# A change to a kernel

A Trainium2 kernel in raw Bass. Each change is traced through the code before it is run; then its result is given, and at the end why.

## The inputs

From the reference program:

~~~python
kernel_name = 'mk_gnn_resnorm_d4_gnn_r8_aa80c3'
~~~

The reference program's inputs, by name, type and shape:

~~~text
x: float32 [256, 768]
src: int32 [4352]
dst: int32 [4352]
edge_type_3: int32 [4352]
edge_type_34: int32 [4352]
L0_gnn_query_embs: float32 [8, 64, 768]
L0_gnn_W_rel1: float32 [3, 768, 768]
L0_gnn_W_root1: float32 [768, 768]
L0_gnn_b1: float32 [768]
L0_gnn_W_rel2: float32 [3, 768, 768]
L0_gnn_W_root2: float32 [768, 768]
L0_gnn_b2: float32 [768]
L0_gnn_Wg: float32 [768, 1536]
L0_gnn_bg: float32 [768]
L0_gnn_Wq: float32 [768, 1536]
L0_gnn_bq: float32 [768]
L1_gnn_W: float32 [768, 768]
L1_gnn_b: float32 [768]
L2_gnn_W1: float32 [3, 768, 768]
L2_gnn_q1: float32 [768, 4]
L2_gnn_k1: float32 [768, 4]
L2_gnn_b1: float32 [768]
L2_gnn_W2: float32 [3, 768, 768]
L2_gnn_q2: float32 [768, 1]
L2_gnn_k2: float32 [768, 1]
L2_gnn_b2: float32 [768]
L3_gnn_W_rel: float32 [34, 768, 768]
L3_gnn_W_root: float32 [768, 768]
L3_gnn_b_rgcn: float32 [768]
L3_gnn_W_gcn: float32 [768, 768]
L3_gnn_b_gcn: float32 [768]
~~~

## The kernel

This version passes the check below. Parts that the changes do not touch are left out, as marked.

~~~python
from contextlib import ExitStack
from itertools import product
import concourse.bass as bass
from concourse import mybir
P = 128
F32 = mybir.dt.float32
F32R = mybir.dt.float32r
BF16 = mybir.dt.bfloat16
I32 = mybir.dt.int32
ALU = mybir.AluOpType
ACT = mybir.ActivationFunctionType
AX = mybir.AxisListType
NODES, FEAT, EDGES = 256, 768, 4352
NT = NODES // P
KC = FEAT // P
EC = EDGES // P
HALF = FEAT // 2
# ... lines 18 to 33 left out
R3, R34 = 3, 34
# ... lines 35 to 37 left out
THIRD = FEAT // 3
# ... lines 39 to 41 left out
EHALF = EC // 2
def build(nc, A):
    with ExitStack() as ctx:
        def sb(name, shape, dt=F32):
            return ctx.enter_context(nc.sbuf_tensor(name, shape, dt))
        def sem(name):
            return ctx.enter_context(nc.semaphore(name))
        PS = ctx.enter_context(nc.psum_tensor("PS", [P, 8, 512], F32))
        at_w = (nc.sbuf_base + 63) // 64 * 64
        W = [sb(f"W{i}", [P, KC, FEAT]) for i in range(2)]
        WR = [nc.alloc_sbuf_tensor_at(f"WR{i}", [P, KC, FEAT], F32R, offset=at_w + i * KC * FEAT * 4) for i in range(2)]
        xN, xT = sb("xN", [P, NT, FEAT]), sb("xT", [P, KC, NODES])
        xTR = nc.alloc_sbuf_tensor_at("xTR", [P, KC, NODES], F32R, offset=at_w + (2 * KC + NT) * FEAT * 4)
        at_h = (nc.sbuf_base + 63) // 64 * 64
        hN, hT = sb("hN", [P, NT, FEAT]), sb("hT", [P, KC, NODES])
        biasN = sb("biasN", [P, 6, FEAT])
# ... lines 58 to 63 stand in the diff
        def put(name, shape, dt, at):
            return nc.alloc_sbuf_tensor_at(name, shape, dt, offset=base + int(at * 1024))
        MT = [put(f"MT{i}", [P, KC, NODES], F32, 6 * i) for i in range(2)]
        CNT = put("CNT", [P, R3, NT, NODES], F32, 12)
        NRM = put("NRM", [P, R3, NT, NODES], F32, 18)
        arena = put("arena", [P, 14848], F32, 41)
        selmem = put("selmem", [P, 3072], F32, 99)
        ident, ones = sb("ident", [P, P]), sb("ones", [P, P])
        iota1, iotab = sb("iota1", [P, NODES]), sb("iotab", [P, NODES], BF16)
        relid = sb("relid", [P, R34])
        keys = sb("keys", [P, 4, EC], I32)
        keyf = sb("keyf", [P, 4, EC])
        ekey = sb("ekey", [P, 2, EC])
# ... lines 77 to 86 left out
        def view(t, at, n, dt=F32):
            v = t[:, at:at + n]
            return v if dt == F32 else v.bitcast(dt)
        QH = [put(f"QH{h}", [P, UNITS, GATE_B, THIRD], F32R, 24 + 24 * h) for h in range(2)]
# ... lines 91 to 97 left out
        qT = [MT[0], MT[1]]
        def tiles3(bank):
            return PS[:, bank:bank + 3, :].rearrange("p b n -> p (b n)").rearrange("p (t q f) -> p t q f", t=NT, q=3)
# ... lines 101 to 106 left out
        E = [put(f"E{i}", [P, EC, NODES], BF16, 72 + 17 * i)[:] for i in range(2)]
# ... lines 108 to 115 left out
        WT = [[put(f"WT{x}{b}", [P, KC, THIRD], F32R, 12 + 12 * b + 6 * i) for b in range(2)] for i, x in enumerate(("hi", "lo"))]
# ... lines 117 to 127 left out
        WS = [[put(f"W{x}{q}", [P, KC, HALF], F32R, 41 + 18 * q + 9 * i) for q in range(3)] for i, x in enumerate(("hi", "lo"))]
        MS = [[put(f"M{x}{b}", [P, KC, NODES], F32R, (95 if b else 0) + 6 * i) for b in range(2)] for i, x in enumerate(("hi", "lo"))]
        XS = [nc.alloc_sbuf_tensor_at(f"X{x}", [P, NT, FEAT], F32R, offset=at_h + 6144 * i) for i, x in enumerate(("hi", "lo"))]
# ... lines 131 to 137 left out
        PROW = put("PROW", [P, EC, P], BF16, 72)
        PCOL = put("PCOL", [P, EC, COLS34], BF16, 80.5)
        PVAL = put("PVAL", [P, EC, COLS34, 2], BF16, 100)
        RELT = nc.alloc_sbuf_tensor_at("RELT", [R34, EDGES], BF16, offset=at_h + 3584)
        KS = sb("KS", [P, 2 * R34, 2])
        t34f = sb("t34f", [P, 3, EC])
# ... lines 144 to 148 left out
        key_ready, rc_step = sem("key_ready"), sem("rc_step")
        slot_tabb = nc.dram_tensor("slot_tabb", (R34 * NODES,), BF16).ap()
        S1L = put("S1L", [P, EC, NODES], BF16, 24)
        A34 = [CNT[:, i] for i in range(2)]
        N34 = [NRM[:, i] for i in range(2)]
        keys_in, x_in, bg_in, small_in, out_done = (sem(n) for n in ("keys_in", "x_in", "bg_in", "small_in", "out_done"))
        q_in = [sem("q_in0"), sem("q_in1")]
        first_in = [sem("first_in0"), sem("first_in1")]
        w_in = [sem("w_in0"), sem("w_in1")]
        rel_w_in = [[sem(f"rel_w_in{j}{q}") for q in range(2)] for j in range(2)]
# ... lines 159 to 164 stand in the diff
        cnt_summed, cnt_copied = sem("cnt_summed"), sem("cnt_copied")
        deg_spread, nrm_ready = sem("deg_spread"), sem("nrm_ready")
        ai_ready, deg_summed, dinv_sd, dinv_ready = sem("ai_ready"), sem("deg_summed"), sem("dinv_sd"), sem("dinv_ready")
        agg_done, mt_copied = sem("agg_done"), sem("mt_copied")
        q_done, qg_hi, qg_ready = sem("q_done"), sem("qg_hi"), sem("qg_ready")
        relu_done = sem("relu_done")
        hg_hi, hg_ready, hg_copied = sem("hg_hi"), sem("hg_ready"), sem("hg_copied")
        sums_done, attn_done, prod_done, red_done = sem("sums_done"), sem("attn_done"), sem("prod_done"), sem("red_done")
        pool_prod = sem("pool_prod")
        qi_copied, qi_turned, qiT_copied, tanh_done = sem("qi_copied"), sem("qi_turned"), sem("qiT_copied"), sem("tanh_done")
# ... lines 175 to 206 left out
        WgT, WqT = A["WgT"], A["WqT"]
        gate_w = [WgT[0:FEAT], WqT[0:FEAT], WqT[FEAT:]]
        stream = [WgT[FEAT:], A["W_root1"]] + [A["W_rel1"][r] for r in range(R3)] + gate_w
        stream += [A["W_root2"]] + [A["W_rel2"][r] for r in range(R3)] + gate_w
        stream += [A["L1_W"]] + [A["W1"][r] for r in range(R3)] + [A["W2"][r] for r in range(R3)] + [A["L3_root"]]
# ... lines 212 to 215 left out
        def _(sp):
            for i, n in enumerate(("src", "dst", "t3", "t34")):
                sp.dma_start(keys[:, i, :], A[n].rearrange("(p c) -> p c", c=EC)).then_inc(keys_in, 16)
            def queries(g, u, h):
                for j in range(4):
                    sp.dma_start(QD[h][HQ * j:HQ * j + HQ, :], A["qU"][u, HQ * h:HQ * h + HQ]).then_inc(qd_in[h], 16)
            for m, w in enumerate(stream):
                if m in (6, 13):
                    g = m // 13
                    if g == 0:
                        sp.wait_ge(slot_found, EC)
# ... lines 227 to 237 left out
                if m < 2:
                    sp.dma_start(qT[m][:], turned(A["qT"])[:, :, m * NODES:(m + 1) * NODES]).then_inc(q_in[m], 16)
                elif m in (3, 4, 5, 6):
                    sp.wait_ge(wr_used, 3 * (m - 2))
                    sp.sem_inc(w_used, 1)
                else:
                    sp.wait_ge(w_used, m - 1)
                if m == 0:
                    for q in range(3):
                        cols = slice(q * THIRD, (q + 1) * THIRD)
                        sp.dma_start(W[0][:, :, cols], turned(w)[:, :, cols]).then_inc(w_in[0] if q == 2 else first_in[q], 16)
                else:
                    sp.dma_start(W[m % 2][:], turned(w)).then_inc(w_in[m % 2], 16)
            for n in range(2 * R34):
                r, q = divmod(n, 2)
                if n < 4:
                    if q == 0:
                        sp.wait_ge(w_used, FIRST34 - 1 + r)
# ... lines 256 to 258 left out
                sp.dma_start(W[(FIRST34 + r) % 2][:, :, cols], turned(A["L3_rel"][r])[:, :, cols]).then_inc(rel_w_in[r % 2][q], 16)
            m = FIRST34 + R34
            sp.wait_ge(w_lo, 2 * R34 - 2)
            sp.dma_start(W[m % 2][:], turned(A["L3_gcn"])).then_inc(w_in[m % 2], 16)
            for t in range(NT):
                sp.wait_ge(ln_done, 2 * 3 + t + 1)
                sp.dma_start(A["out"][t * P:(t + 1) * P, :], xN[:, t, :]).then_inc(out_done, 16)
            sp.wait_ge(out_done, 16 * NT)
        @block.gpsimd
        def _(pool):
            steps = [0]
            def then(ins):
                steps[0] += 1
                ins.then_inc(pool_step, 1)
                pool.wait_ge(pool_step, steps[0])
# ... lines 274 to 280 stand in the diff
                                allow_small_or_imprecise_dtypes=True))
            then(nc.gpsimd.memset(onesb[:], 1.0))
            then(nc.gpsimd.memset(ones[:], 1.0))
            then(nc.gpsimd.affine_select(out=UT[:], in_=ones[:], compare_op=ALU.is_gt, fill=0.0, base=0,
                                         pattern=[[1, P]], channel_multiplier=-1))
            then(nc.gpsimd.memset(RED, 0.0))
            for j in range(4):
                v = RED[HQ * j:HQ * j + HQ]
                then(nc.gpsimd.affine_select(out=v, in_=v, compare_op=ALU.not_equal, fill=1.0, base=j,
                                             pattern=[[4, QUADS], [-1, BN]], channel_multiplier=0))
# ... lines 291 to 296 stand in the diff
            def third_lo_first(w):
                part = third_turned(WR[(1 + w // 3) % 2], w % 3)
                pool.wait_ge(wr_hi, w + 1)
                nc.gpsimd.tensor_tensor(part, third_turned(W[(1 + w // 3) % 2], w % 3), WH[(w + 1) % 3][:].bitcast(F32),
                                        ALU.subtract).then_inc(wr_ready, 1)
            third_lo_first(0)
            third_lo_first(1)
            pool.wait_ge(cnt_summed, R3)
            pool.dma_start(RELT[:], A["t34"].partition_broadcast(R34)).then_inc(rel_in, 16)
            third_lo_first(2)
            for i, n in enumerate(("b1", "b2", "bq")):
                pool.dma_start(biasT[:, i, :], A[n].rearrange("(t p) -> p t", t=KC), allow_slow_non_contiguous=True).then_inc(relu_bias_in, 16)
            for t, n in ((qk1, "qk1"), (qk2, "qk2")):
                pool.dma_start(t[:], turned(A[n])).then_inc(small_in, 16)
# ... lines 311 to 317 left out
            for i, n in enumerate(("b_gcn", "L1_b", "L2_b1", "L2_b2", "b_rgcn")):
                pool.dma_start(biasN[:, i, :], A[n].partition_broadcast(P)).then_inc(small_in, 16)
            for g in range(2):
                pool.wait_ge(hg_ready, GATE_B * (g + 1))
                pool.dma_start(QH[1][64:P], QH[0][64:P]).then_inc(hg_copied, 16)
                for c in range(2, STEPS, 4):
# ... lines 324 to 329 left out
                    nc.gpsimd.tensor_tensor(PRDP[k % 2], SIGP, QD[h], ALU.mult).then_inc(pool_prod, 1)
            pool.wait_ge(tab_out, 16)
            pool.wait_ge(wt_used, 3 * 2 * R3)
            pool.dma_start(SLB[:], slot_tabb.partition_broadcast(P)).then_inc(slots_in, 16)
        @block.tensor
        def _(pe):
            def weights(m):
                pe.wait_ge(w_in[m % 2], 16 * (m // 2 + 1))
            def keep_busy(count, bank):
                for _ in range(count):
                    pe.matmul(PS[:, bank, 0:NODES], iotab[:, 0:P], iotab[:], start=True, stop=True)
            def natural(bank, T, Wm, first=True, last=True, ready=None, tile_sem=None):
                for t in range(NT):
                    if t and tile_sem:
                        mm.then_inc(tile_sem, 1)
                    for h in range(2):
                        for k in range(KC):
                            if ready and t == h == 0 and k % 2 == 0:
                                ready(k // 2)
                            mm = pe.matmul(PS[:, bank + 2 * t + h, 0:HALF], T[:, k, t * P:(t + 1) * P],
                                           Wm[:, k, h * HALF:(h + 1) * HALF],
                                           start=first and k == 0, stop=last and k == KC - 1, skip_group_check=not first)
                return mm
            def turned_product(bank, T, Wm, first=True, last=True, between=None, ready=None, bank_sem=None):
                for m in range(KC):
                    if between and m:
                        between(m - 1)
                    for k in range(KC):
                        if ready and m == 0 and k % 2 == 0:
                            ready(k // 2)
                        mm = pe.matmul(PS[:, bank + m // 2, (m % 2) * NODES:(m % 2 + 1) * NODES], Wm[:, k, m * P:(m + 1) * P],
                                       T[:, k, :], start=first and k == 0 and m % 2 == 0,
                                       stop=last and k == KC - 1 and m % 2 == 1, skip_group_check=True)
# ... lines 363 to 365 left out
            def look_up_slots(i):
# ... lines 367 to 371 left out
                for c in range(6 * i, min(6 * i + 6, EC)):
                    if i and c % 2 == 0:
                        pe.wait_ge(slot_found, c - 4)
                    mm = pe.matmul(PS[:, 3 + c // 2 % 3, (c % 2) * NODES:(c % 2 + 1) * NODES], RELT[:, c::EC], SLOTB,
# ... lines 376 to 378 left out
            def sort_edges():
                pe.wait_ge(place_ready, 1)
                for c in range(EC):
                    mm = pe.matmul(PS[:, 6, 0:2 * COLS34], PROW[:, c, :], PVAL[:, c].rearrange("p a b -> p (a b)"),
                                   start=c == 0, stop=c == EC - 1)
                mm.then_inc(sort_done, 1)
            def counts(n, e, bank=4, S1=S1):
                pe.wait_ge(e_ready, n + 1)
                pe.wait_ge(cnt_copied, n)
                for s in range(NT):
                    for c in range(EC):
                        mm = pe.matmul(PS[:, bank, s * NODES:(s + 1) * NODES], S1[:, c, s * P:(s + 1) * P], E[e][:, c, :],
                                       start=c == 0, stop=c == EC - 1)
                mm.then_inc(cnt_summed, 1)
            def spread_counts(n, cnt, bank=5):
                pe.wait_ge(cnt_copied, n + 1)
                pe.wait_ge(nrm_ready, n)
                for s in range(NT):
                    mm = pe.matmul(PS[:, bank, 0:NODES], ones[:], cnt[:, s, :], start=s == 0, stop=s == NT - 1)
                mm.then_inc(deg_spread, 1)
            def natural3(T, Wm, bank=0, first=False, last=False, tiles=range(NT), thirds=range(3), ready=None):
                for t in tiles:
                    for q in thirds:
                        at = 3 * t + q
                        out = PS[:, bank + at // 2, (at % 2) * THIRD:(at % 2 + 1) * THIRD]
                        for k in range(KC):
                            if ready and at == 0 and k % 2 == 0:
                                ready(k // 2)
                            mm = pe.matmul(out, T[:, k, t * P:(t + 1) * P], Wm[:, k, q * THIRD:(q + 1) * THIRD],
                                           start=first and k == 0 and at % 2 == 0,
                                           stop=last and k == KC - 1 and at % 2 == 1, skip_group_check=True)
                return mm
# ... lines 411 to 420 left out
            def turn_part(j):
                for t in range(NT):
                    for k in (2 * j, 2 * j + 1):
                        bank, at = (6 + t, k) if k < 4 else (5, 2 * t + k - 4)
                        mm = pe.transpose(PS[:, bank, at * P:(at + 1) * P], hT[:, k, t * P:(t + 1) * P], ident[:])
                return mm
            def to_turned(bank, N, ready=None):
                for t in range(NT):
                    if ready:
                        ready(t)
                    for k in range(KC):
# ... lines 432 to 442 stand in the diff
                for s in range(NT):
                    mm = pe.matmul(PS[:, 6 + h, s * NODES:(s + 1) * NODES], S1[:, c, s * P:(s + 1) * P], E[1][:, c, :],
# ... lines 445 to 464 stand in the diff
                T = (TS[0], xTR if p == 0 else TS[1])
                for q in range(3):
                    w = 3 * p + q
                    pe.wait_ge(wr_ready, w + 1)
                    Wq = (WH[(w + 1) % 3], third_turned(WR[(1 + p) % 2], q))
                    for ks in ((0, 1, 2, 3), (4, 5)) if q == 0 else (range(KC),):
                        for c in range(2):
                            for k in ks:
                                if q == 0 and c == 0 and k % 2 == 0:
                                    if p:
# ... lines 475 to 477 left out
                                for a, b in ((0, 0), (1, 0), (0, 1)):
                                    mm = pe.matmul(PS[:, q, c * NODES:(c + 1) * NODES], Wq[b][:, k, c, :], T[a][:, k, :],
                                                   start=p == 0 and k == 0 and a == b == 0 and c == 0,
                                                   stop=p == R3 and k == KC - 1 and b == 1 and c == 1, skip_group_check=True)
# ... lines 482 to 487 left out
            def split_product(p, after_first=None):
                for q in range(3):
                    w = 3 * p + q
                    pe.wait_ge(wl_ready, w + 1)
                    for ks in ((0, 1, 2, 3), (4, 5)) if q == 0 else (range(KC),):
                        for c in range(2):
                            for k in ks:
# ... lines 495 to 499 left out
                                for a, b in ((0, 0), (1, 0), (0, 1)):
                                    mm = pe.matmul(PS[:, q, c * NODES:(c + 1) * NODES], WL[b][w % 2][:, k, c, :], TS[a][:, k, :],
                                                   start=p == 0 and k == 0 and a == b == 0 and c == 0,
                                                   stop=p == R3 and k == KC - 1 and b == 1 and c == 1, skip_group_check=True)
# ... lines 504 to 506 left out
            for g in range(2):
# ... lines 508 to 518 left out
                for r in range(R3):
# ... lines 520 to 529 left out
                    if n == 0:
                        pe.wait_ge(qg_ready, 8)
                        pe.wait_ge(run_ready, 1)
                        pe.matmul(PS[:, 4, 0:R34], UT[:], RUN.rearrange("p (r c) -> p r c", r=R34)[:, :, EC - 1],
                                  start=True, stop=True).then_inc(offs_done, 1)
                        pe.wait_ge(d1_ready, 1)
                        for c in range(EC):
                            mm = pe.matmul(PS[0:R34, 5, NODES:2 * NODES], OHB[:, :, c], E[1][:, c, :], start=c == 0, stop=c == EC - 1)
                        mm.then_inc(c34_done, 1)
                    if n == 1:
                        pe.wait_ge(bad_ready, 1)
                        pe.matmul(PS[:, 4, 0:1], ones[0:R34, :], bad[0:R34, 0:1], start=True, stop=True).then_inc(bad_summed, 1)
                        pe.wait_ge(ai_ready, 1)
                        for t in range(NT):
                            for s in range(NT):
                                mm = pe.matmul(PS[:, 5, t:t + 1], AI[:, s, t * P:(t + 1) * P], ones[:, 0:1],
# ... lines 546 to 549 left out
                if g:
                    pe.wait_ge(w_used, m0 + 4)
                weights(m0 + 4)
                if g == 0:
                    pe.wait_ge(slot_found, EC)
                natural3(hT, W[(m0 + 4) % 2], bank=3, first=True, last=True,
                         ready=lambda j: pe.wait_ge(relu_done, 3 * g + j + 1)).then_inc(w_used, 1)
# ... lines 557 to 559 left out
                turned_product(0, hT, W[(m0 + 5) % 2], bank_sem=hq_done).then_inc(w_used, 1)
# ... lines 561 to 577 left out
                def reduce(c):
# ... lines 579 to 587 left out
                    for b in range(GATE_B):
                        mm = pe.matmul(PS[32 * b:32 * b + 32, 6 + u % 2, 0:THIRD], RED[:, i % QUADS, :],
# ... lines 590 to 605 left out
                turned_product(3, qiT, W[(m0 + 6) % 2], between=first_part, bank_sem=aq_done,
                               ready=lambda j: pe.wait_ge(qiT_copied, 3 * g + j + 1)).then_inc(w_used, 1)
# ... lines 608 to 620 left out
            for t in range(NT):
                for c in range(R3 * NT):
                    at = t * R3 * NT + c
# ... lines 624 to 630 left out
            natural(4, xT, W[m % 2], ready=x_ready(1), tile_sem=rows_done).then_inc(w_used, 1)
# ... lines 632 to 653 left out
            def queries_keys(l, r, H, qk):
# ... lines 655 to 657 left out
                for t in range(NT):
                    at = (t * R3 + r) * 2 * H
# ... lines 660 to 663 left out
            def rows(n, bank, after_second=None):
                for q in range(3):
# ... lines 666 to 669 left out
                    for t in range(NT):
                        at = 3 * t + q
# ... lines 672 to 682 left out
            for l, (H, qk) in enumerate(((HEADS1, qk1), (1, qk2))):
# ... lines 684 to 709 left out
                def weighted_sum(u):
# ... lines 711 to 715 left out
                    for part in range(FEAT // H // width):
                        at = h * (FEAT // H) + part * width
                        bank = u % 2 if l == 0 else 2 * t + part
# ... lines 719 to 746 left out
            natural(0, xT, W[m % 2], ready=x_ready(2)).then_inc(w_used, 1)
# ... lines 748 to 792 left out
            def scatter(w, last=False):
# ... lines 794 to 798 left out
                for t in range(NT):
                    for part in range(2):
                        mm = pe.matmul(PS[:, 2 * t + q, 0:HALF], CT[j][:, t * P:(t + 1) * P],
                                       YS[part][s % 2][:], start=False, stop=w >= 2 * R34 - 2 and part == 1,
                                       skip_group_check=True)
                return mm.then_inc(enc_done if last else scat_done, 1)
            overflow = pe.value_load(flag[0:1, 0:1])
            with pe.If(overflow < 1):
# ... lines 807 to 826 left out
                scatter(2 * R34 - 1, last=True)
            with pe.Else():
                pe.wait_ge(s1_ready, 1)
                counts(R3, 1, S1=S1L)
                spread_counts(R3, A34[0])
                def relation(r, j, nxt=True, last=False):
                    if nxt:
                        counts(r + (R3 + 1), j % 2, S1=S1L)
# ... lines 835 to 841 left out
                    mm = natural(0, MT[j], W[(FIRST34 + j) % 2], first=False, last=last)
                    mm.then_inc(rel_done, 1)
                    pe.wait_ge(rel_done, r + 3)
                    pe.sem_inc(w_lo, 2)
                pe.sem_inc(rel_done, 2)
# ... lines 847 to 850 left out
                relation(R34 - 1, 1, nxt=False, last=True)
                pe.wait_ge(rel_done, R34 + 2)
                pe.sem_inc(enc_done, 1)
# ... lines 854 to 860 left out
            pe.wait_ge(w_in[m % 2], 16 * (FIRST34 // 2 + 1))
            natural(4, hT, W[m % 2], ready=h_ready, tile_sem=rows_done).then_inc(w_used, 1)
            gcn_aggregate(2)
        @block.scalar
        def _(act):
            def turned_out(bank):
                return PS[:, bank:bank + 3, :].rearrange("p b (k n) -> p (b k) n", k=2)
            def counts_copy(n, cnt, bank=4):
                act.wait_ge(cnt_summed, n + 1)
                nc.scalar.copy(cnt, PS[:, bank, :].rearrange("p (s n) -> p s n", s=NT)).then_inc(cnt_copied, 1)
            def mt_copy(n, buf):
                for j in range(3):
                    act.wait_ge(agg_done, n * 3 + (j + 1))
                    nc.scalar.copy(MT[buf][:, 2 * j:2 * j + 2, :], PS[:, 6 + j % 2, :].rearrange("p (k n) -> p k n", k=2)
                                   ).then_inc(mt_copied, 1)
            def third_hi_first(w):
                m = 1 + w // 3
                if w % 3 == 0:
                    act.wait_ge(w_in[m % 2], 16 * (m // 2 + 1))
# ... lines 880 to 891 stand in the diff
                    nc.scalar.copy(query_rows(0, t, j, h), query_sums(t, j, h)).then_inc(qg_hi, 1)
                if t == 0:
                    counts_copy(2, CNT[:, 2], bank=6)
                    act.wait_ge(cnt_summed, R3)
                    third_hi_first(2)
            def third_hi_turned(w):
                m = 8 + w // 3
                if w % 3 == 0:
                    act.wait_ge(w_in[m % 2], 16 * (m // 2 + 1))
                if w >= 2:
                    act.wait_ge(wl_used, w - 1)
                nc.scalar.copy(WL[0][w % 2][:], third_turned(W[m % 2], w % 3)).then_inc(wl_hi, 1)
            for g in range(2):
                if g:
                    for p in range(R3 + 1):
                        for w in range(3 * p + 2, 3 * p + 4):
                            if w < 3 * (R3 + 1):
                                third_hi_turned(w)
                        for j in range(3):
                            if p < R3:
                                act.wait_ge(agg_done, (R3 + p) * 3 + j + 1)
                                nc.scalar.copy(TS[0][:, 2 * j:2 * j + 2, :], PS[:, 6 + j % 2, :].rearrange("p (k n) -> p k n", k=2)
# ... lines 914 to 916 left out
                for r in range(R3 if g == 0 else 0):
                    third_hi_first(3 * r + 3)
                    third_hi_first(3 * r + 4)
# ... lines 920 to 922 left out
                    for j in range(3):
                        act.wait_ge(agg_done, 3 * r + j + 1)
                        nc.scalar.copy(TS[0][:, 2 * j:2 * j + 2, :], PS[:, 6 + j % 2, :].rearrange("p (k n) -> p k n", k=2)
                                       ).then_inc(mt_hi, 1)
                    third_hi_first(3 * r + 5)
                if g == 0:
                    act.wait_ge(relu_bias_in, 48)
                    act.wait_ge(rows_looked, EC // 2)
# ... lines 931 to 939 left out
                act.wait_ge(w_used, 7 * g + 6)
                for b in range(GATE_B):
                    nc.scalar.copy(node_rows(0, b), tiles3(3)[32 * b:32 * b + 32]).then_inc(hg_hi, 1)
                for j in range(3):
                    if j < 2:
                        act.wait_ge(hq_done, 2 * g + j + 1)
                    else:
                        act.wait_ge(w_used, 7 * g + 7)
                    nc.scalar.copy(hqT[:, 2 * j:2 * j + 2, :], PS[:, j, :].rearrange("p (k n) -> p k n", k=2)).then_inc(hq_copied, 1)
# ... lines 949 to 969 left out
                for j in range(3):
# ... lines 971 to 974 left out
                    if g == 0:
                        act.wait_ge(gate_part, j + 1)
                        nc.scalar.copy(TS[0][:, 2 * j:2 * j + 2, :], hT[:, 2 * j:2 * j + 2, :]).then_inc(hs_hi, 1)
# ... lines 978 to 980 left out
            def turn_x(n):
                act.wait_ge(x_turned, n)
                for j in (0, 2):
                    nc.scalar.copy(xT[:, 2 * j:2 * j + 2, :], PS[:, j, :].rearrange("p (k n) -> p k n", k=2)).then_inc(xT_ready, 1)
            def scale_rows(n):
                for t in range(NT):
# ... lines 987 to 990 left out
                    else:
                        act.wait_ge(w_used, 16 if n == 1 else FIRST34 + 1)
# ... lines 993 to 995 left out
            nc.scalar.copy(CN.rearrange("p t c -> p (t c)"), PS[:, 0:3, :].rearrange("p b n -> p (b n)")).then_inc(cn_copied, 1)
            norm_x(1)
            turn_x(1)
            def third_hi(w):
                n, q = divmod(w, 3)
                m = 16 + n
                if q == 0:
                    act.wait_ge(w_in[m % 2], 16 * (m // 2 + 1))
                if w >= 2:
                    act.wait_ge(wt_used, w - 1)
                nc.scalar.copy(WT[0][w % 2][:], W[m % 2][:, :, q * THIRD:(q + 1) * THIRD]).then_inc(wt_hi, 1)
# ... lines 1007 to 1011 left out
            def turned_hi(bank):
                for i in range(3):
                    nc.scalar.copy(TS[0][:, 2 * i:2 * i + 2, :], PS[:, bank + i, :].rearrange("p (k n) -> p k n", k=2)
# ... lines 1015 to 1017 left out
            for l, H in enumerate((HEADS1, 1)):
# ... lines 1019 to 1022 left out
                for r in range(R3):
                    for w in range(9 * l + 3 * r, 9 * l + 3 * r + 3):
                        if w == 9 * l + 8:
                            rows_out(2)
                            act.wait_ge(xr_turned, 9 * l + 8)
                            nc.scalar.copy(XT[:, 2, 2:4, :], PS[:, 7, :].rearrange("p (k n) -> p k n", k=2)).then_inc(xrT_act, 1)
# ... lines 1029 to 1045 left out
                def turned_probs(u):
                    act.wait_ge(p_turned, u + 1)
                    nc.scalar.copy(PT[u % 2], PS[:, 6:8, :].rearrange("p b (c n) -> p (b c) n", c=4)[:, 0:R3 * NT, :]
# ... lines 1049 to 1069 left out
            def weight_hi(w):
# ... lines 1071 to 1076 left out
                nc.scalar.copy(WS[0][w % 3][:], W[(FIRST34 + r) % 2][:, :, q * HALF:(q + 1) * HALF]).then_inc(w_hi, 1)
            def counts_hi(p):
# ... lines 1079 to 1081 left out
                nc.scalar.copy(BB[:], PS[:, 7, :]).then_inc(bb_ready, 1)
            def sums_hi(p, i):
# ... lines 1084 to 1086 left out
                nc.scalar.copy(MS[0][p % 2][:, 2 * i:2 * i + 2, :], PS[:, 6 + i % 2, :].rearrange("p (k n) -> p k n", k=2)
# ... lines 1088 to 1099 left out
            with act.If(overflow < 1):
                nc.scalar.copy(XS[0][:], xN[:]).then_inc(xs_hi, 1)
# ... lines 1102 to 1134 left out
            for j in (0, 2):
                nc.scalar.copy(hT[:, 2 * j:2 * j + 2, :], PS[:, 4 + j, :].rearrange("p (k n) -> p k n", k=2)).then_inc(hT_act, 1)
# ... lines 1137 to 1139 left out
        def _(dve):
            steps = [0]
            def then(ins):
                steps[0] += 1
                ins.then_inc(dve_step, 1)
                dve.wait_ge(dve_step, steps[0])
            V = nc.vector
            def onehot(out, key):
                for c in range(EC):
                    ins = V.tensor_scalar(out[:, c, :], iotab[:], key[:, c:c + 1], None, ALU.is_equal)
                return ins
            then(V.memset(eps[:], 1e-5))
            dve.wait_ge(keys_in, 64)
            then(V.tensor_copy(keyf[:], keys[:]))
            then(V.tensor_scalar(keyf[:, 0:2, :], keyf[:, 0:2, :], 1.0, None, ALU.add))
            dve.wait_ge(consts, 1)
            then(V.scalar_tensor_tensor(out=ekey[:, 0, :], in0=keyf[:, 2, :], scalar=1.5, in1=keyf[:, 1, :], op0=ALU.is_lt, op1=ALU.mult))
            then(V.tensor_scalar(ekey[:, 1, :], keyf[:, 2, :], STEP - 1.0, 1.0, ALU.mult, ALU.add))
            for c in range(EC):
                V.tensor_scalar(S1[:, c, :], iotab[:], keyf[:, 0, c:c + 1], None, ALU.is_equal)
# ... lines 1160 to 1165 stand in the diff
                low, high = (CNT[:, 0], CNT[:, 1]) if h == 0 else (NRM[:, 1], NRM[:, 2])
# ... lines 1167 to 1176 stand in the diff
                then(V.tensor_scalar(RC[:, 0, :], PS[:, 7, n % 2 * NODES:(n % 2 + 1) * NODES], 1.0, None, ALU.max))
                then(V.reciprocal(RC[:, 1, :], RC[:, 0, :]))
                V.tensor_tensor(NRM[:, n], CNT[:, n], RC[:, 1, :].unsqueeze(1).to_broadcast([P, NT, NODES]), ALU.mult
                                ).then_inc(nrm_ready, 1)
            def query_lo(t):
                for j, h in product(range(2), range(2)):
                    dve.wait_ge(qg_hi, 4 * t + 2 * j + h + 1)
                    V.tensor_tensor(query_rows(1, t, j, h), query_sums(t, j, h), query_rows(0, t, j, h).bitcast(F32),
                                    ALU.subtract).then_inc(qg_ready, 1)
            def sums_lo_first(r):
                for j in range(3):
                    dve.wait_ge(mt_hi, 3 * r + j + 1)
                    V.tensor_tensor(TS[1][:, 2 * j:2 * j + 2, :], PS[:, 6 + j % 2, :].rearrange("p (k n) -> p k n", k=2),
                                    TS[0][:, 2 * j:2 * j + 2, :].bitcast(F32), ALU.subtract).then_inc(mt_copied, 1)
# ... lines 1191 to 1194 left out
            V.tensor_tensor(xTR[:], xT[:], TS[0][:].bitcast(F32), ALU.subtract).then_inc(xs1_ready, 1)
            dve.wait_ge(cnt_summed, R3)
            rel = keyf[:, 3, :]
            then(V.tensor_tensor(OH, relid[:].unsqueeze(2).to_broadcast([P, R34, EC]), rel.unsqueeze(1).to_broadcast([P, R34, EC]),
                                 ALU.is_equal))
# ... lines 1200 to 1202 left out
            V.tensor_tensor_scan(RUN, KEEP, OH.rearrange("p r c -> p (r c)"), 0.0, ALU.mult, ALU.add).then_inc(run_ready, 1)
# ... lines 1204 to 1206 left out
            dve.wait_ge(consts, 2)
# ... lines 1208 to 1216 left out
            then(V.tensor_tensor(RV, RV, offs[:].unsqueeze(2).to_broadcast([P, R34, EC]), ALU.add))
            then(V.tensor_tensor(RV, RV, OH, ALU.mult))
# ... lines 1219 to 1222 left out
            then(V.scalar_tensor_tensor(out=t34f[:, 0, :], in0=t34f[:, 1, :], scalar=float(-P), in1=t34f[:, 0, :],
                                        op0=ALU.mult, op1=ALU.add))
            then(V.scalar_tensor_tensor(out=t34f[:, 1, :], in0=rel, scalar=2.0, in1=t34f[:, 1, :], op0=ALU.mult, op1=ALU.add))
# ... lines 1226 to 1229 left out
            then(V.tensor_tensor_scan(INCL, ones[0:R34, 0:1].to_broadcast([R34, NODES]), PRES, 0.0, ALU.mult, ALU.add))
            then(V.tensor_tensor(SLOT1, INCL, PRES, ALU.mult))
# ... lines 1232 to 1236 left out
            V.tensor_scalar(RELT[:], RELT[:], 1.0, pidx1[0:R34, 0:1], ALU.add, ALU.is_equal).then_inc(relt_ready, 1)
            V.tensor_tensor(PROW[:], iota1[:, 0:P].unsqueeze(1).to_broadcast([P, EC, P]),
                            t34f[:, 0, :].unsqueeze(2).to_broadcast([P, EC, P]), ALU.is_equal)
            then(V.tensor_tensor(PCOL[:], iota1[:, 0:COLS34].unsqueeze(1).to_broadcast([P, EC, COLS34]),
                                 t34f[:, 1, :].unsqueeze(2).to_broadcast([P, EC, COLS34]), ALU.is_equal))
# ... lines 1242 to 1246 left out
            for c in range(EC):
                if c % 2 == 0:
                    dve.wait_ge(rows_looked, c // 2 + 1)
                V.tensor_tensor_reduce(E[1][:, c, :], PS[:, 3 + c // 2 % 3, (c % 2) * NODES:(c % 2 + 1) * NODES], E[1][:, c, :],
                                       1.0, 0.0, ALU.mult, ALU.add, t34f[:, 2, c:c + 1]).then_inc(slot_found, 1)
            dve.wait_ge(slot_found, EC)
            V.tensor_tensor(PVAL[:, :, :, 0], PCOL[:], keyf[:, 0, :].unsqueeze(2).to_broadcast([P, EC, COLS34]), ALU.mult)
            V.tensor_tensor(PVAL[:, :, :, 1], PCOL[:], t34f[:, 2, :].unsqueeze(2).to_broadcast([P, EC, COLS34]), ALU.mult
# ... lines 1255 to 1260 left out
            def third_lo_turned(w):
                dve.wait_ge(wl_hi, w + 1)
                V.tensor_tensor(WL[1][w % 2][:], third_turned(W[(8 + w // 3) % 2], w % 3), WL[0][w % 2][:].bitcast(F32),
                                ALU.subtract).then_inc(wl_ready, 1)
                if w % 3 == 2:
                    dve.wait_ge(wl_ready, w + 1)
                    dve.sem_inc(w_used, 1)
            for g in range(2):
                for b in range(GATE_B):
                    dve.wait_ge(hg_hi, GATE_B * g + b + 1)
                    V.tensor_tensor(node_rows(1, b), tiles3(3)[32 * b:32 * b + 32], node_rows(0, b).bitcast(F32),
                                    ALU.subtract).then_inc(hg_ready, 1)
# ... lines 1273 to 1277 left out
                def copy_sum(u):
                    dve.wait_ge(red_done, g * STEPS + UB * (u + 1))
                    V.tensor_copy(qiU[:, u, :], PS[:, 6 + u % 2, 0:THIRD]).then_inc(qi_copied, 1)
                for c in range(STEPS):
# ... lines 1282 to 1291 left out
                    V.tensor_tensor(PRD[k % 4], sig, QD[h], ALU.mult).then_inc(prod_done, 1)
# ... lines 1293 to 1305 left out
                for j in range(3):
# ... lines 1307 to 1309 left out
                    else:
                        dve.wait_ge(w_used, 7 * g + 8)
# ... lines 1312 to 1316 left out
                    if g == 0:
                        dve.wait_ge(hs_hi, j + 1)
                        V.tensor_tensor(TS[1][:, ks, :], hT[:, ks, :], TS[0][:, ks, :].bitcast(F32), ALU.subtract).then_inc(hs_ready, 1)
                rest = PS[:, 5, :].rearrange("p (t f) -> p t f", t=NT)
                if g == 0:
# ... lines 1322 to 1325 left out
                    V.tensor_copy(hN[:, :, 512:FEAT], rest).then_inc(hN_ready, 1)
# ... lines 1327 to 1336 left out
                if g == 0:
                    for p in range(R3 + 1):
# ... lines 1339 to 1341 left out
                        for j in range(3):
                            if p < R3:
                                dve.wait_ge(mt_hi, 3 * (R3 + p) + j + 1)
                                V.tensor_tensor(TS[1][:, 2 * j:2 * j + 2, :], PS[:, 6 + j % 2, :].rearrange("p (k n) -> p k n", k=2),
                                                TS[0][:, 2 * j:2 * j + 2, :].bitcast(F32), ALU.subtract).then_inc(mt_copied, 1)
# ... lines 1347 to 1352 left out
            def normalise(n):
# ... lines 1354 to 1358 left out
                for t in range(NT):
                    V.tensor_scalar(xN[:, t, :], xN[:, t, :], mv[:, t, 0:1], rstd[:, t:t + 1], ALU.subtract, ALU.mult).then_inc(ln_done, 1)
# ... lines 1361 to 1377 left out
            def third_lo(w):
                n, q = divmod(w, 3)
                dve.wait_ge(wt_hi, w + 1)
                V.tensor_tensor(WT[1][w % 2][:], W[n % 2][:, :, q * THIRD:(q + 1) * THIRD], WT[0][w % 2][:].bitcast(F32),
                                ALU.subtract).then_inc(wt_ready, 1)
                if q == 2:
                    dve.wait_ge(wt_ready, w + 1)
                    dve.sem_inc(w_used, 1)
            def rows_lo_turned(l):
                for i in range(3):
                    dve.wait_ge(ts_hi, 3 * l + i + 1)
                    V.tensor_tensor(TS[1][:, 2 * i:2 * i + 2, :], PS[:, 4 * l + i, :].rearrange("p (k n) -> p k n", k=2),
                                    TS[0][:, 2 * i:2 * i + 2, :].bitcast(F32), ALU.subtract).then_inc(ts_ready, 1)
# ... lines 1391 to 1394 left out
            V.tensor_scalar(NM, CN, 0.5, MASKED, ALU.is_lt, ALU.mult).then_inc(cn_ready, 1)
            dve.wait_ge(cn_ready, 1)
            u0 = 0
            for l, (H, bias) in enumerate(((HEADS1, 2), (1, 3))):
# ... lines 1399 to 1417 left out
                V.tensor_scalar(qkN[:, :, :, 0:2 * H], PS[:, 3, 0:NT * R3 * 2 * H].rearrange("p (t r h) -> p t r h", t=NT, r=R3),
                                -1.0, None, ALU.mult).then_inc(qkn_copied, 1)
# ... lines 1420 to 1426 left out
                def head_out(u):
# ... lines 1428 to 1430 left out
                    V.scalar_tensor_tensor(out=hN[:, t, cols], in0=PS[:, u % 2, 0:FEAT // H], scalar=zinv[:, u:u + 1],
                                           in1=biasN[:, bias, cols], op0=ALU.mult, op1=ALU.add).then_inc(evicted, 1)
# ... lines 1433 to 1469 left out
            def weight_lo(w):
# ... lines 1471 to 1474 left out
                V.tensor_tensor(WS[1][w % 3][:], W[(FIRST34 + r) % 2][:, :, q * HALF:(q + 1) * HALF], WS[0][w % 3][:].bitcast(F32),
                                ALU.subtract).then_inc(w_lo, 1)
# ... lines 1477 to 1495 left out
            def sums_lo(p, i):
                dve.wait_ge(ms_hi, 3 * p + i + 1)
                V.tensor_tensor(MS[1][p % 2][:, 2 * i:2 * i + 2, :], PS[:, 6 + i % 2, :].rearrange("p (k n) -> p k n", k=2),
                                MS[0][p % 2][:, 2 * i:2 * i + 2, :].bitcast(F32), ALU.subtract).then_inc(ms_ready, 1)
            def rows_lo(w):
                p, s = divmod(w, 4)
                dve.wait_ge(y_hi, w + 1)
                V.scalar_tensor_tensor(out=YS[1][s % 2][:], in0=PS[:, 4 + s % 2, 0:HALF], scalar=rcs[:, p % 2, s // 2:s // 2 + 1],
                                       in1=YS[0][s % 2][:].bitcast(F32), op0=ALU.mult, op1=ALU.subtract).then_inc(y_ready, 1)
# ... lines 1505 to 1507 left out
            def onehot34(r, rel, buf):
                dve.wait_ge(cnt_summed, r + 2)
                keys34(rel, buf).then_inc(key_ready, 1)
                dve.wait_ge(key_ready, r + 1)
                onehot(E[buf], ekey[:, buf, :]).then_inc(e_ready, 1)
            def normalise34(r, j):
# ... lines 1514 to 1519 left out
                V.tensor_tensor(N34[j], A34[j], RC[:, 1, :].unsqueeze(1).to_broadcast([P, NT, NODES]), ALU.mult).then_inc(nrm_ready, 1)
            dve.wait_ge(slots_in, 16)
            overflow = dve.value_load(flag[0:1, 0:1])
            with dve.If(overflow < 1):
# ... lines 1524 to 1526 left out
                V.tensor_tensor(XS[1][:], xN[:], XS[0][:].bitcast(F32), ALU.subtract).then_inc(xs_ready, 1)
# ... lines 1528 to 1552 left out
            with dve.Else():
                onehot(S1L[:], keyf[:, 0, :]).then_inc(s1_ready, 1)
# ... lines 1555 to 1563 left out
            for t in range(NT):
                V.tensor_tensor(hN[:, t, :].rearrange("p (h f) -> p h f", h=2), PS[:, 2 * t:2 * t + 2, 0:HALF],
                                biasN[:, 4, :].rearrange("p (h f) -> p h f", h=2), ALU.add).then_inc(h1_copied, 1)
# ... lines 1567 to 1606 left out
~~~

## The check

Each version is built for the chip and then run in the instruction-level simulator with its race detector on. The run must end, and the outputs must be finite and agree with the reference within bounds. A version can fail by a data race, a semaphore race, a deadlock, NaN or inf, wrong values, a read of memory that it has not written, or a refusal by the build. The simulator fills memory that was never written with NaN and refuses most reads of bytes that still belong to an earlier tile.

## Change 1, to the kernel above

~~~diff
--- before.py
+++ after.py
@@ -58,6 +58,9 @@
         S1 = nc.alloc_sbuf_tensor_at("S1", [P, EC, NODES], BF16, offset=at_h)
         SMALL = 16 * 7
         WH = [nc.alloc_sbuf_tensor_at(f"WH{i}", [P, KC, 2, P], F32R, offset=at_h + 1024 * (12 + 6 * i)) for i in range(3)]
+        BG = nc.alloc_sbuf_tensor_at("BG", [33, FEAT], F32R, offset=at_h + 1024 * 20)
+        ROWS2F = nc.alloc_sbuf_tensor_at("ROWS2F", [33, P], F32, offset=at_h + 1024 * 23)
+        ROWS2 = nc.alloc_sbuf_tensor_at("ROWS2", [33, P], F32R, offset=at_h + 1024 * 23 + 512)
         AI = sb("AI", [P, NT, NODES])
         base = (nc.sbuf_base + 63) // 64 * 64
         ctx.enter_context(nc.sbuf_tensor("stretch", [P, 111 * 256], F32))
@@ -159,6 +162,7 @@
         qd_in = [sem("qd_in0"), sem("qd_in1")]
         w_used = sem("w_used")
         pool_step, consts = sem("pool_step"), sem("consts")
+        rows2_set, bg_hi, bg_ready, half_read = sem("rows2_set"), sem("bg_hi"), sem("bg_ready"), sem("half_read")
         dve_step = sem("dve_step")
         sel_ready, s1_ready, e_ready = sem("sel_ready"), sem("s1_ready"), sem("e_ready")
         chunk_ready = sem("chunk_ready")
@@ -274,7 +278,11 @@
             then(nc.gpsimd.iota(iota1[:], pattern=[[1, NODES]], base=1, channel_multiplier=0,
                                 allow_small_or_imprecise_dtypes=True))
             nc.gpsimd.tensor_copy(iotab[:], iota1[:]).then_inc(consts, 1)
-            pool.dma_start(biasN[:, 5, :], A["bg"].partition_broadcast(P)).then_inc(bg_in, 16)
+            pool.dma_start(biasN[0:33, 5, :], A["bg"].partition_broadcast(33)).then_inc(bg_in, 16)
+            then(nc.gpsimd.memset(ROWS2F[:], 0.0))
+            then(nc.gpsimd.memset(ROWS2F[0:1, :], 1.0))
+            nc.gpsimd.memset(ROWS2F[32:33, :], 1.0).then_inc(rows2_set, 1)
+            pool.wait_ge(rows2_set, 1)
             then(nc.gpsimd.iota(relid[:], pattern=[[1, R34]], base=0, channel_multiplier=0,
                                 allow_small_or_imprecise_dtypes=True))
             then(nc.gpsimd.iota(pidx1[:], pattern=[[0, 1]], base=1, channel_multiplier=1,
@@ -291,6 +299,10 @@
             then(nc.gpsimd.memset(ident[:], 0.0))
             nc.gpsimd.affine_select(out=ident[:], in_=ident[:], compare_op=ALU.not_equal, fill=1.0, base=0,
                                     pattern=[[-1, P]], channel_multiplier=1).then_inc(consts, 1)
+            pool.wait_ge(consts, 2)
+            pool.wait_ge(bg_hi, 2)
+            nc.gpsimd.tensor_tensor(BG[32:33, :], biasN[32:33, 5, :], BG[32:33, :].bitcast(F32), ALU.subtract).then_inc(bg_ready, 1)
+            pool.wait_ge(bg_ready, 1)
             pool.wait_ge(w_in[0], 16)
             pool.dma_start(xN[:], A["x"].rearrange("(t p) f -> p t f", p=P)).then_inc(x_in, 16)
             pool.dma_start(xT[:], turned(A["xT"])).then_inc(x_in, 16)
@@ -432,11 +444,16 @@
                         mm = pe.transpose(PS[:, bank + k // 2, (k % 2) * NODES + t * P:(k % 2) * NODES + (t + 1) * P],
                                           N[:, t, k * P:(k + 1) * P], ident[:])
                 return mm
-            pe.wait_ge(consts, 2)
-            pe.wait_ge(bg_in, 16)
-            for at in range(4 * 3):
-                pe.matmul(PS[:, at // 2, (at % 2) * THIRD:(at % 2 + 1) * THIRD], ones[0:1, :],
-                          biasN[0:1, 5, at % 3 * THIRD:(at % 3 + 1) * THIRD], start=at % 2 == 0, stop=False, skip_group_check=True)
+            pe.wait_ge(bg_ready, 1)
+            for u in range(2):
+                for bank, at, f, n in ((0, 0, 0, 512), (1, 0, 512, 256), (1, 256, 0, 256), (2, 0, 256, 512)):
+                    pe.matmul(PS[:, 3 * u + bank, at:at + n], ROWS2[:], BG[:, f:f + n], start=at == 0, stop=False,
+                              skip_group_check=True)
+            pe.wait_ge(q_in[0], 16)
+            for q in range(3):
+                pe.wait_ge(w_in[0] if q == 2 else first_in[q], 16)
+                mm = natural3(qT[0], W[0], last=True, thirds=[q])
+            mm.then_inc(q_done, 1)
             for c in range(EC):
                 h, i = divmod(c, EHALF)
                 pe.wait_ge(chunk_ready, c + 1)
@@ -445,20 +462,22 @@
                                    start=i == 0 and s == 0, stop=i == EHALF - 1 and s == NT - 1, skip_group_check=True)
                 if i == EHALF - 1:
                     mm.then_inc(cnt_summed, 1)
-            pe.wait_ge(q_in[0], 16)
-            for q in range(3):
-                pe.wait_ge(w_in[0] if q == 2 else first_in[q], 16)
-                mm = natural3(qT[0], W[0], last=True, thirds=[q])
-            mm.then_inc(q_done, 1)
+            pe.wait_ge(e_ready, R3)
+            pe.wait_ge(half_read, 1)
+            for s in range(NT):
+                for c in range(EC):
+                    mm = pe.matmul(PS[:, 6, s * NODES:(s + 1) * NODES], S1[:, c, s * P:(s + 1) * P], E[0][:, c, :],
+                                   start=c == 0, stop=c == EC - 1)
+            mm.then_inc(cnt_summed, 1)
+            pe.wait_ge(q_in[1], 16)
+            natural3(qT[1], W[0], bank=3, last=True, tiles=[0])
+            pe.wait_ge(consts, 2)
             pe.wait_ge(cnt_copied, 2)
             for s in range(NT):
                 mm = pe.matmul(PS[:, 7, :], ones[:], CNT[:, 0:2, s, :], start=s == 0, stop=s == NT - 1)
             mm.then_inc(deg_spread, 2)
-            counts(2, 0, bank=6)
-            pe.wait_ge(q_in[1], 16)
-            natural3(qT[1], W[0], bank=3, last=True, tiles=[0])
+            natural3(qT[1], W[0], bank=3, last=True, tiles=[1]).then_inc(w_used, 1)
             spread_counts(2, CNT[:, 2], bank=7)
-            natural3(qT[1], W[0], bank=3, last=True, tiles=[1]).then_inc(w_used, 1)
             pe.wait_ge(qg_ready, 4)
             def first_product(p):
                 turn = 0
@@ -880,12 +899,15 @@
                 if w >= 3:
                     act.wait_ge(wr_used, w - 2)
                 nc.scalar.copy(WH[(w + 1) % 3][:], third_turned(W[m % 2], w % 3)).then_inc(wr_hi, 1)
-            act.wait_ge(cnt_summed, 1)
-            third_hi_first(0)
-            third_hi_first(1)
+            act.wait_ge(rows2_set, 1)
+            nc.scalar.copy(ROWS2[:], ROWS2F[:]).then_inc(bg_hi, 1)
+            act.wait_ge(bg_in, 16)
+            nc.scalar.copy(BG[:], biasN[0:33, 5, :]).then_inc(bg_hi, 1)
             for t in range(NT):
                 act.wait_ge(q_done if t == 0 else w_used, 1)
                 if t == 0:
+                    third_hi_first(0)
+                    third_hi_first(1)
                     act.wait_ge(x_in, 32)
                     nc.scalar.copy(TS[0][:], xT[:]).then_inc(xs1_hi, 1)
                 for j, h in product(range(2), range(2)):
@@ -1160,6 +1182,8 @@
                 V.tensor_scalar(E[1][:, c, :], iotab[:], ekey[:, 0, c:c + 1], ekey[:, 1, c:c + 1], ALU.is_equal, ALU.mult
                                 ).then_inc(chunk_ready, 1)
             dve.wait_ge(chunk_ready, EC)
+            then(V.scalar_tensor_tensor(out=ekey[:, 0, :], in0=keyf[:, 2, :], scalar=2.0, in1=keyf[:, 1, :], op0=ALU.is_equal, op1=ALU.mult))
+            onehot(E[0], ekey[:, 0, :]).then_inc(e_ready, R3)
             for h in range(2):
                 dve.wait_ge(cnt_summed, h + 1)
                 both = PS[:, 6 + h, :].rearrange("p (s n) -> p s n", s=NT)
@@ -1167,10 +1191,9 @@
                 then(V.tensor_scalar(NRM[:, 0], both, STEP / 4, 1.0 / STEP, ALU.subtract, ALU.mult))
                 then(V.tensor_scalar(high, NRM[:, 0], ROUND, ROUND, ALU.add, ALU.subtract))
                 then(V.scalar_tensor_tensor(out=low, in0=high, scalar=-STEP, in1=both, op0=ALU.mult, op1=ALU.add))
+                dve.sem_inc(half_read, 1)
             V.tensor_tensor(CNT[:, 0], CNT[:, 0], NRM[:, 1], ALU.add).then_inc(cnt_copied, 1)
             V.tensor_tensor(CNT[:, 1], CNT[:, 1], NRM[:, 2], ALU.add).then_inc(cnt_copied, 1)
-            then(V.scalar_tensor_tensor(out=ekey[:, 0, :], in0=keyf[:, 2, :], scalar=2.0, in1=keyf[:, 1, :], op0=ALU.is_equal, op1=ALU.mult))
-            onehot(E[0], ekey[:, 0, :]).then_inc(e_ready, R3)
             onehot(E[1], keyf[:, 1, :]).then_inc(d1_ready, 1)
             def normalise_counts(n):
                 dve.wait_ge(deg_spread, n + 1)
~~~

### Trace

1. The hunks, in order.
- Allocations: BG [33,768] F32R at at_h+20K, ROWS2F [33,128] F32 at +23K, ROWS2 F32R at +23.5K.
- Semaphores: rows2_set, bg_hi, bg_ready and half_read are added.
- Pool, early: the bg DMA shrinks to 33 partitions of biasN row 5. Three memsets of ROWS2F are added.
- Pool, later: it waits for consts 2 and bg_hi 2, then subtracts on partition 32 of BG.
- PE, start: eight F32R bias matmuls into banks 0-5 replace twelve. The qT[0] product and q_done move ahead of the chunk counts.
- PE, middle: the third count goes to bank 6 behind e_ready 3 and half_read 1. Tile 0 of qT[1] and the wait for consts 2 follow. Then come the wait for cnt_copied 2, the ones matmul in bank 7, tile 1 and the spread of count 2.
- Act: the ROWS2 and BG copies are added. third_hi_first(0) and (1) move behind q_done.
- DVE: the E[0] one-hot moves before the halves, and each half adds 1 to half_read.

2. Bytes, relative to at_h. hN is 0-6K, hT 6-12K and biasN 12-30K, whose row 5 is 27-30K. S1 is 34*256*2 = 17408 bytes, 0-17K. WH0 is 12-18K, WH1 18-24K and WH2 24-30K. BG fills 20-23K, ROWS2F 23-23.5K and ROWS2 23.5-24K, all inside WH1 and clear of S1 and of biasN row 5. RELT spans 3584 to 12288 and stays clear.

3. Can WH overwrite the bias operands too early? third_hi_first(0) writes WH[1] and third_hi_first(1) writes WH[2]. Both now come after `act.wait_ge(q_done if t == 0 else w_used, 1)`. q_done rides on the last qT[0] matmul, and the Trainium skill's TensorE page says matmuls start and complete in program order, so all eight bias matmuls have finished. The Pool read of biasN[32:33,5] precedes bg_ready, on which PE waited. third_hi_first(2) writes WH0, which overlaps S1, and waits for cnt_summed 3. This closes.

4. Who writes the bias operands before use? ROWS2F is zeroed, then row 0 is set. Both go through `then`, which waits. The third memset raises rows2_set. Act waits for it, copies ROWS2, waits for bg_in 16 and copies BG. That gives bg_hi = 2. Pool waits for 2 and writes BG row 32 = bg - hi, with all operands on partition 32 and none in PSUM. PE waits for bg_ready 1. Rows 1-31 of BG are finite and meet zero weights, so the sum is hi + lo. Act and Pool write the operands as F32R. This closes.

5. Are the bias columns right? Bank 0 takes features 0-511. Bank 1 takes 512-767, then tile 1's 0-255. Bank 2 takes 256-767. This is the layout of natural3, where at = 3t+q. `start=at == 0` clears bank 1 once; its second matmul has no start, finds clear bits and overwrites. No output exceeds 512 columns. This closes.

6. Do Act's TS[0] and query-row writes now overlap the chunk matmuls? q_done no longer follows the chunks, so these writes may run while PE reads S1 and E[1]. TS and the query_rows views are defined in lines left out. In the earlier order the same Act writes could already run beside counts(2, 0), which reads S1 and E[0], and E[1] stays live after them for d1_ready. QH is at 24-72K of base, while E[1] begins at 89K. Nothing printed shows an overlap.

7. Is the E[0] one-hot safe where it now stands? ekey[:,0] is rewritten after `dve.wait_ge(chunk_ready, EC)`, so all 34 chunk operations that read it are complete. E[0] at 72-89K is disjoint from E[1] at 89-106K. e_ready goes to 3 when the last one-hot completes, and PE waits for 3. E[1] is rewritten only after cnt_summed 2. This closes.

8. Is bank 6 safe? For h=0, DVE reads bank 6 in two operations passed to `then`, each waited on, and only then runs `dve.sem_inc(half_read, 1)`. A sequencer increment does not itself show completion, but the waits before it do. PE restarts bank 6 after half_read 1. DVE may read bank 7 meanwhile, which is a different bank. This closes.

9. What does cnt_copied mean now? It has three early increments. Two are from DVE:
`V.tensor_tensor(CNT[:, 0], CNT[:, 0], NRM[:, 1], ALU.add).then_inc(cnt_copied, 1)`
and the same for CNT[:,1]. One is from Act, in `counts_copy(2, CNT[:, 2], bank=6)`, behind `act.wait_ge(cnt_summed, n + 1)`, which is 3.
Before the change, counts(2, 0, bank=6) ran `pe.wait_ge(cnt_copied, n)` with n=2 ahead of raising cnt_summed to 3. Act's increment could only be the third.

10. Does another edge replace that one? The new third count waits for e_ready 3 and half_read 1. half_read 1 proves only that DVE finished h=0. Then `mm.then_inc(cnt_summed, 1)` makes 3. DVE may still be inside h=1, with three operations and both additions ahead. Act's other waits before this point are q_done, x_in and those for the W[1] load; none comes from DVE's later half. Act's increment is therefore unordered with both DVE increments.

11. Running the values: cnt_summed = 3 and DVE is slow in h=1. Act copies CNT[:,2], so cnt_copied = 1. DVE finishes CNT[:,0], so cnt_copied = 2. PE stands at `pe.wait_ge(cnt_copied, 2)` and passes. It issues `ones[:], CNT[:, 0:2, s, :]`, which reads CNT[:,1] while DVE may still be writing it. Does tile 0 of qT[1] between them close this? It only adds PE time and waits on nothing from DVE. In the usual timing 68 count matmuls take longer than DVE's few operations, so the values may come out right. The wait for 2 can nevertheless be met by Act plus one DVE increment as well as by the two DVE increments.

12. The rest. spread_counts(2) waits for cnt_copied 3, the full total. Bank 7 is rewritten for it behind nrm_ready 2. w_used 1 comes after tile 1, and Act's t=1 and SP's m=2 wait for it without a cycle. Pool's wait for bg_hi needs only Act's first two copies, which need Pool's earlier memsets and DMA, so there is no deadlock.

13. Weighing: memory aliases, bias arithmetic and bank use close. The fault is the cnt_copied wait at 2, which three increments from two unordered engines can meet. The ambiguity exists on every schedule. The data race on CNT[:,1] follows from it, and its wrong values show only on a late DVE. The forecast is a semaphore race, with the data race as its secondary face.

Verdict before the run: it fails with a semaphore race (chance of passing: 12 in 100).

### Result

The version failed with a semaphore race.

~~~text
SemaphoreRace: PE (I-958) waits for semaphore $132 cnt_copied >= 2, which can be met by DVE (I-10095) (incremented it to 1), DVE (I-10096) (incremented it to 2) and also by DVE (I-10095) (incremented it to 1), Activation (I-8445) (incremented it to 3): on hardware the wait may pass after either.
~~~

## Trying a fix

Steps 9 to 11 found this fault: PE (I-958) waits for `cnt_copied` 2, which DVE I-10095 and I-10096 or I-10095 and Activation I-8445 can supply. The repair must order Act's increment behind both DVE increments; a wait before `counts_copy` leaves PE's early third count untouched.

~~~diff
--- before.py
+++ after.py
@@ -914,4 +914,5 @@
                     nc.scalar.copy(query_rows(0, t, j, h), query_sums(t, j, h)).then_inc(qg_hi, 1)
                 if t == 0:
+                    act.wait_ge(cnt_copied, 2)
                     counts_copy(2, CNT[:, 2], bank=6)
                     act.wait_ge(cnt_summed, R3)
~~~

Act's own wait can be met only by DVE's two increments, so its copy is always the third, ordered after those that PE counts at 2. The totals stay the same. DVE's additions need only PE's first two sums and no printed Act step, so no cycle appears. `half_read` has a single raiser, and its second increment follows the first. The remaining risk is an alias in the left-out definitions of TS and the query rows. Chance of passing: 85 in 100.

The patched version passed the check.

The run confirms that the one wait cures the race in the simulator; the patched version was not run on a chip. It gives up the overlap of Activation's third-count copy with DVE's second half. The forecast's "no printed Act step" is false: the sums behind DVE's additions follow `pe.wait_ge(bg_ready, 1)`, which needs Act's `ROWS2` and `BG` copies. Both precede the new wait, so no cycle follows. The forecast's "must" is too strict: ordering Act's increment after PE's wait, or giving DVE's two additions a semaphore of their own, would also remove the ambiguity.

## Why change 1 failed

By the check's message, a partial count must not be reachable by different sets of increments. Before the change PE passed two waits for `cnt_copied` 2, one ahead of the ones matmul and one inside `counts(2, 0, bank=6)`, before the sum that raises `cnt_summed` to 3, so Act's increment came after both. The change drops the second wait and moves the first behind that sum. On a chip the engines are independent, says the Trainium skill's architecture page, and unsynchronised access is a real hazard. A late DVE would let PE read `CNT[:, 1]` unfinished.

The trace in hindsight. The forecast was right, by the right cause. Steps 9 and 10 decided it. Step 9 holds but names only the wait inside `counts`; the wait ahead of the ones matmul gave the same order. Step 10's list of Act's waits is incomplete: it leaves out `rows2_set` and `bg_in`. Both are raised by Pool's instructions and not by DVE, so its conclusion stands. Step 11's alternative is the one that the message names.

Step 6 rested on left-out lines for the TS and `query_rows` views, and step 11's remark on usual timing is an estimate. The patched version, which adds only one wait, settles the doubt about aliasing on the simulator's terms, and bears out the steps on the BG operands and bank 6. It has neither the semaphore race nor the following race on `CNT[:, 1]`.

To carry over. When a wait is dropped or moved past a signal that another engine waits for, list every engine that increments the wait's semaphore. Check that each increment which a partial-count wait does not count is still ordered after that wait or after the increments that it counts.
